# A change to a kernel

A Trainium2 kernel in raw Bass. Each change is traced through the code before it is run; then its result is given, and at the end why.

## The inputs

From the reference program:

~~~python
kernel_name = 'mk_adj_resnorm_d1_adj_r2_fb7ef5'
~~~

The reference program's inputs, by name, type and shape:

~~~text
x: float32 [128, 128, 384]
adj: float32 [128, 128, 128]
L0_gnn_Wl: float32 [2, 384, 384]
L0_gnn_bl: float32 [2, 384]
L0_gnn_Ws: float32 [2, 384, 384]
L0_gnn_bs: float32 [2, 384]
L0_gnn_Wr: float32 [2, 384, 384]
L0_gnn_br: float32 [2, 384]
L0_gnn_ln_w: float32 [2, 384]
L0_gnn_ln_b: float32 [2, 384]
~~~

## The kernel

This version passes the check below.

~~~python
from contextlib import ExitStack
import concourse.bass as bass
from concourse import mybir
F32 = mybir.dt.float32
F32R = mybir.dt.float32r
ALU = mybir.AluOpType
ACT = mybir.ActivationFunctionType
AX = mybir.AxisListType
P = 128
B = 32
UP, LOW, SELF = range(3)
HI, LO = range(2)
TERMS = [(HI, HI), (LO, HI), (HI, LO)]
NEGMAX, EXPSUM, ADJSUM, DENOM, DIAG, COLS = range(6)
ATTN_EPS = 1e-10
GNN_EPS = 1e-12
OUT_EPS = 1e-5
MOST = 3.4e38
def graph_block(nc: bass.Bass, xT: bass.AP, x: bass.AP, adj: bass.AP, WT: bass.AP, bias: bass.AP,
                gain_cols: bass.AP, shift_cols: bass.AP, gain_row: bass.AP, shift_row: bass.AP, out: bass.AP):
    G, N, D = x.shape
    C = D // P
    assert N == P and D == C * P and G % 4 == 0 and G >= 16
    SCALE = float(D) ** -0.5
    FIRST, LAST = 8, G - 4
    UNROLL = 4
    END = G + 5
    with ExitStack() as ctx:
        def sb(name, shape, dtype=F32):
            return ctx.enter_context(nc.sbuf_tensor(name, shape, dtype))
        def bank(name, shape):
            return ctx.enter_context(nc.psum_tensor(name, shape, F32))
        def sem(name):
            return ctx.enter_context(nc.semaphore(name))
        w_raw = sb("w_raw", [P, 2, 3, C, D])
        w = sb("w", [P, 2, 3, 2, C, D], F32R)
        bias_all = sb("bias_all", [P, 2, 3, D])
        gain1 = sb("gain1", [P, C])
        shift1 = sb("shift1", [P, C])
        gain2 = sb("gain2", [P, D])
        shift2 = sb("shift2", [P, D])
        ident = sb("ident", [P, P])
        ident_r = sb("ident_r", [P, P], F32R)
        sides = sb("sides", [P, 2, P])
        neg_half = sb("neg_half", [P, 1])
        xt_raw = sb("xt_raw", [P, 2, C, N])
        xn = sb("xn", [P, 2, D])
        adj_tile = [sb("adj_layer1", [P, 2, N]), sb("adj_layer2", [P, 2, N])]
        hT = [sb("hT_layer1", [P, 2, 2, C, N], F32R), sb("hT_layer2", [P, 2, 2, C, N], F32R)]
        cross = [sb(f"cross{k}", [P, N], F32R) for k in (1, 2)]
        U = [sb(f"scores{k}", [P, N]) for k in (1, 2)]
        A = [sb(f"attn{k}", [P, N]) for k in (1, 2)]
        diag_scratch = [sb(f"diag_scratch{k}", [P, N]) for k in (1, 2)]
        AT = [sb(f"attnT{k}", [P, 2, N]) for k in (1, 2)]
        AT_split = [sb(f"attnT_split{k}", [P, 2, 2, N], F32R) for k in (1, 2)]
        A_blocks = sb("attn_blocks", [P, 2, 2, N])
        AT_whole = sb("attnT_whole", [P, 2, N])
        rows_blocks = sb("rows_blocks", [P, D])
        rowsT = sb("rowsT", [P, C, N])
        proj = [sb(f"proj{k}", [P, 3, D]) for k in (1, 2)]
        proj_split = [sb(f"proj_split{k}", [P, 2, 2, D], F32R) for k in (1, 2)]
        gathered = sb("gathered", [P, D])
        normed = sb("normed", [P, D])
        stats6 = sb("stats6", [P, 3, 6])
        rows = [sb(f"rows{k}", [P, 4, COLS]) for k in (1, 2)]
        y = sb("y", [P, D])
        moments = sb("moments", [P, 3, 2])
        neg_mean = sb("neg_mean", [P, 3])
        eps_units = [sb(f"eps_units{k}", [P, 4]) for k in (1, 2)]
        veps = sb("veps", [P, 3])
        rstd = sb("rstd", [P, 3])
        nbias = sb("nbias", [P, 3])
        o = sb("o", [P, 2, D])
        p_proj = bank("p_proj", [P, 3, 512])
        p_gather = [bank("p_gather1", [P, 512]), bank("p_gather2", [P, 512])]
        p_score = [bank("p_score1", [P, 4, N]), bank("p_score2", [P, 4, N])]
        E = [p_score[0][:, 2, :], p_score[1][:, 2, :]]
        p_rows = bank("p_rows", [P, 4, N])
        p_attnT = p_rows[:, 3, :]
        ident_p = [p_score[0][:, 3, :], p_score[1][:, 3, :]]
        attn_mem = [nc.dram_tensor(f"attn_mem_{slot}", (P, 2, N), F32, kind="Internal").ap() for slot in range(2)]
        rows_mem = [nc.dram_tensor(f"rows_mem_{slot}", (P, D), F32, kind="Internal").ap() for slot in range(2)]
        def home(k, b):
            return p_gather[0] if k == 0 or isinstance(b, int) and b == G - 1 else p_gather[1]
        def ctx_rows(k, b):
            return gathered[:] if k == 0 else home(k, b)[:, 0:D]
        relu_T = p_rows[:, 0:C, :]
        s_w = [[sem(f"s_w{k}_{name}") for name in ("up", "low", "self")] for k in (1, 2)]
        s_bias = [sem("s_bias1"), sem("s_bias2")]
        s_const = sem("s_const")
        s_xt = [sem("s_xt_even"), sem("s_xt_odd")]
        s_xn = [sem("s_xn_even"), sem("s_xn_odd")]
        s_adj = [[sem("s_adj1_even"), sem("s_adj1_odd")], [sem("s_adj2_even"), sem("s_adj2_odd")]]
        s_out = [sem("s_out_even"), sem("s_out_odd")]
        s_attn_out = [sem("s_attn_out_even"), sem("s_attn_out_odd")]
        s_attn_in = [sem("s_attn_in_even"), sem("s_attn_in_odd")]
        s_rows_out = [sem("s_rows_out_even"), sem("s_rows_out_odd")]
        s_rows_in = [sem("s_rows_in_even"), sem("s_rows_in_odd")]
        s_setup = sem("s_setup")
        s_ident_r = sem("s_ident_r")
        s_ident_p = sem("s_ident_p")
        s_w_hi = [[sem(f"s_w_hi{k}_{name}") for name in ("up", "low", "self")] for k in (1, 2)]
        s_w_lo = [sem("s_w_lo1"), sem("s_w_lo2")]
        def per_layer(name):
            return [sem(f"{name}1"), sem(f"{name}2")]
        s_hi = per_layer("s_hi")
        s_lo = per_layer("s_lo")
        s_parts = per_layer("s_parts")
        s_score = per_layer("s_score")
        s_cross = per_layer("s_cross")
        s_negmax = per_layer("s_negmax")
        s_exp = per_layer("s_exp")
        s_attn = per_layer("s_attn")
        s_diag = per_layer("s_diag")
        s_denom2 = per_layer("s_denom2")
        s_attn_blocks = per_layer("s_attn_blocks")
        s_attnT = sem("s_attnT")
        s_side = per_layer("s_side")
        s_side_hi = per_layer("s_side_hi")
        s_side_lo = per_layer("s_side_lo")
        s_proj = per_layer("s_proj")
        s_self = per_layer("s_self")
        s_biased = per_layer("s_biased")
        s_self_biased = per_layer("s_self_biased")
        s_proj_hi = per_layer("s_proj_hi")
        s_proj_lo = per_layer("s_proj_lo")
        s_gather = per_layer("s_gather")
        s_whole = per_layer("s_whole")
        s_stats = per_layer("s_stats")
        s_moments = per_layer("s_moments")
        s_veps = per_layer("s_veps")
        s_rstd = per_layer("s_rstd")
        s_nbias = sem("s_nbias")
        s_normed = sem("s_normed")
        s_rows_blocks = sem("s_rows_blocks")
        s_normedT = sem("s_normedT")
        s_relu = sem("s_relu")
        s_scaled = sem("s_scaled")
        s_shifted = sem("s_shifted")
        s_y = sem("s_y")
        s_y_stats = sem("s_y_stats")
        s_y_moments = sem("s_y_moments")
        s_y_rstd = sem("s_y_rstd")
        s_y_nbias = sem("s_y_nbias")
        s_y_veps = sem("s_y_veps")
        s_o = sem("s_o")
        def live(i, b):
            return not isinstance(i, int) or 0 <= b < G
        def done(eng, s, b):
            if not isinstance(b, int) or b >= 0:
                eng.wait_ge(s, b + 1)
        def moved(eng, pair, b, slot):
            if not isinstance(b, int) or b >= 0:
                eng.wait_ge(pair[slot], (b - slot) * 8 + 16)
        def attn_moves(i, slot):
            return (i - slot) * 8 + (16 if slot == 1 else 0)
        def direct(i, k, b):
            return isinstance(i, int) and (0 <= b < 2 if k == 0 else G - 2 <= b < G)
        def direct_rows(i, b):
            return isinstance(i, int) and b == G - 1
        def attn_layers(i):
            first = 0 if live(i, i + 1) and not direct(i, 0, i + 1) else 1
            last = 2 if live(i, i - 3) and not direct(i, 1, i - 3) else 1
            return first, last
        def done_apart(eng, s, b):
            count = b + 1 if isinstance(b, int) else eng.snap(b + 1)
            eng.wait_ge(s_setup, 5)
            eng.wait_ge(s, count)
        def low_projections(op, eng, k, b):
            done(eng, s_proj_hi[k], b)
            op.tensor_tensor(proj_split[k][:, LO], proj[k][:, UP:LOW + 1, :],
                             proj_split[k][:, HI].bitcast(F32), ALU.subtract).then_inc(s_proj_lo[k], 1)
        def last_graph(i):
            return isinstance(i, int) and i == G + 2
        def draining(i):
            return isinstance(i, int) and i >= G
        def by_vector(i, k, b):
            return isinstance(i, int) and (0 <= b < 2 if k == 0 else G - 2 <= b < G)
        def run(eng, iteration):
            for i in range(FIRST):
                iteration(i, i % 2)
            with eng.Fori(FIRST, LAST - UNROLL + 1, UNROLL) as i:
                for n in range(UNROLL):
                    iteration(i + n, n % 2)
            for i in range(LAST, END):
                iteration(i, i % 2)
        def row_slot(k, b, slot):
            return slot + 2 if k == 1 and isinstance(b, int) and b >= G - 2 else slot
        def col(k, b, slot, which):
            return rows[k][:, row_slot(k, b, slot), which:which + 1]
        def units(k, b, slot):
            slot = row_slot(k, b, slot)
            return eps_units[k][:, slot:slot + 1]
        block = ctx.enter_context(nc.Block())
        @block.sync
        def _(sp):
            for b in (0, 1, 2):
                if b == 2:
                    done(sp, s_lo[0], 0)
                sp.dma_start(xt_raw[:, b % 2], xT[b]).then_inc(s_xt[b % 2], 16)
                if b == 0:
                    for which in range(3):
                        sp.dma_start(w_raw[:, 0, which], WT[0, :, which]).then_inc(s_w[0][which], 16)
                if b < 2:
                    sp.dma_start(adj_tile[0][:, b], adj[b]).then_inc(s_adj[0][b], 16)
                if b == 1:
                    sp.dma_start(bias_all[:, 0], bias[0].partition_broadcast(P)).then_inc(s_bias[0], 16)
                    for which in range(3):
                        sp.dma_start(w_raw[:, 1, which], WT[1, :, which]).then_inc(s_w[1][which], 16)
                    sp.dma_start(bias_all[:, 1], bias[1].partition_broadcast(P)).then_inc(s_bias[1], 16)
                    sp.dma_start(gain1[:], gain_cols).then_inc(s_const, 16)
                    sp.dma_start(shift1[:], shift_cols).then_inc(s_const, 16)
                    sp.dma_start(gain2[:], gain_row.partition_broadcast(P)).then_inc(s_const, 16)
                    sp.dma_start(shift2[:], shift_row.partition_broadcast(P)).then_inc(s_const, 16)
            def store_attn(i, slot):
                first, last = attn_layers(i)
                if first == 0:
                    sp.wait_ge(s_attn_blocks[0], i)
                elif last == 2:
                    sp.wait_ge(s_attn_blocks[1], i - 2)
                if first < last:
                    sp.dma_start(attn_mem[slot][:, first:last], A_blocks[:, slot, first:last]).then_inc(
                        s_attn_out[slot], 16)
            def load_attn(i, slot):
                first, last = attn_layers(i)
                if first == last:
                    return
                sp.wait_ge(s_attn_out[slot], attn_moves(i, slot))
                blocks = attn_mem[slot].rearrange("(r a) k (s b) -> s a k r b", a=B, b=B)
                for s in range(4):
                    sp.dma_start(AT_whole[s * B:(s + 1) * B, first:last, :].rearrange("a k (r b) -> a k r b", b=B),
                                 blocks[s][:, first:last]).then_inc(s_attn_in[slot], 16)
            def store_rows(b, slot):
                done(sp, s_rows_blocks, b)
                sp.dma_start(rows_mem[slot], rows_blocks[:]).then_inc(s_rows_out[slot], 16)
            def load_rows(i, b, slot):
                sp.wait_ge(s_rows_out[slot], (b - slot) * 8 + 16)
                blocks = rows_mem[slot].rearrange("(r a) (c s b) -> s a c r b", a=B, b=B, c=C)
                for s in range(4):
                    if s == 3 and live(i, i):
                        sp.wait_ge(s_side[0], i + 1)
                    sp.dma_start(rowsT[s * B:(s + 1) * B, :, :].rearrange("a c (r b) -> a c r b", b=B),
                                 blocks[s]).then_inc(s_rows_in[slot], 16)
            done(sp, s_diag[0], 0)
            sp.dma_start(adj_tile[0][:, 0], adj[2]).then_inc(s_adj[0][0], 16)
            def iteration(i, p):
                q = 1 - p
                if live(i, i + 3):
                    done(sp, s_lo[0], i + 1)
                    sp.dma_start(xt_raw[:, q], xT[i + 3]).then_inc(s_xt[q], 16)
                if live(i, i - 1):
                    done(sp, s_attn[1], i - 3)
                    sp.dma_start(adj_tile[1][:, q], adj[i - 1]).then_inc(s_adj[1][q], 16)
                if live(i, i - 1) and not direct_rows(i, i - 1):
                    store_rows(i - 1, q)
                store_attn(i, p)
                if live(i, i - 3):
                    done(sp, s_y, i - 5)
                    sp.dma_start(xn[:, q], x[i - 3]).then_inc(s_xn[q], 16)
                if live(i, i - 1) and not direct_rows(i, i - 1):
                    load_rows(i, i - 1, q)
                if draining(i) and live(i, i - 4):
                    done(sp, s_side[1], i - 4)
                load_attn(i, p)
                if live(i, i + 3):
                    done(sp, s_attn[0], i + 1)
                    sp.dma_start(adj_tile[0][:, q], adj[i + 3]).then_inc(s_adj[0][q], 16)
                if live(i, i - 5):
                    done(sp, s_o, i - 5)
                    sp.dma_start(out[i - 5], o[:, q]).then_inc(s_out[q], 16)
            run(sp, iteration)
            moved(sp, s_out, G - 2, 0)
            moved(sp, s_out, G - 1, 1)
        @block.tensor
        def _(pe):
            def score_step(k, slot, n):
                return nc.tensor.matmul(p_score[k][:, HI:LO + 1, :], hT[k][:, slot, HI, n, :],
                                        hT[k][:, slot, HI:LO + 1, n, :], start=(n == 0), stop=(n == C - 1))
            def project_step(k, slot, which, n):
                c, (mv, st) = n // 3, TERMS[n % 3]
                return nc.tensor.matmul(p_proj[:, which, 0:D], hT[k][:, slot, st, c, :],
                                        w[:, k, which, mv, c, :], start=(n == 0), stop=(n == 8))
            def project_and_score(i, k, b, slot, other, b_other, slot_other, b_before, first, last_part,
                                  b_gather=None):
                project, score = live(i, b), live(i, b_other)
                if project:
                    before, b_last = (1 - k, b_before) if live(i, b_before) else (k, b - 1)
                    done(pe, s_biased[before], b_last)
                for n in range(18):
                    if project:
                        if isinstance(b, int) and b == 0 and n % 3 == 0:
                            pe.wait_ge(s_w_lo[k], n // 3 + 1)
                        last = project_step(k, slot, UP + n // 9, n % 9)
                    if score and n == first:
                        done(pe, s_lo[other], b_other)
                        done(pe, s_diag[other], b_other - 1)
                    if score and n >= first and (n - first) % 2 == 0 and (n - first) // 2 < C:
                        step = score_step(other, slot_other, (n - first) // 2)
                        if (n - first) // 2 == C - 1:
                            step.then_inc(s_parts[other], 1)
                    if b_gather is not None and n == 16:
                        gather(k, b_gather)
                    if score and n == last_part:
                        done(pe, s_cross[other], b_other)
                        nc.tensor.matmul(p_score[other][:, HI, :], cross[other][:], ident_r[:], start=False,
                                         stop=True, skip_group_check=True).then_inc(s_score[other], 1)
                if project:
                    last.then_inc(s_proj[k], 1)
                    if direct(i, k, b):
                        done(pe, s_attn[k], b)
                        if k == 1:
                            done(pe, s_lo[1], G - 1)
                        nc.tensor.transpose(p_attnT, A[k][:], ident[:]).then_inc(s_attnT, 1)
                    done(pe, s_self_biased[before], b_last)
                    if isinstance(b, int) and b == 0:
                        pe.wait_ge(s_w_lo[k], 3 * C)
                    for n in range(9):
                        last = project_step(k, slot, SELF, n)
                    last.then_inc(s_self[k], 1)
            def gather(k, b):
                done(pe, s_side_lo[k], b)
                done(pe, s_proj_lo[k], b)
                if k == 0:
                    done(pe, s_whole[0], b - 1)
                elif isinstance(b, int) and b == G - 1:
                    done(pe, s_whole[0], b)
                else:
                    done(pe, s_y, b - 1)
                for side in (UP, LOW):
                    for n, (mv, st) in enumerate(TERMS):
                        last = nc.tensor.matmul(home(k, b)[:, 0:D], AT_split[k][:, st, side, :],
                                                proj_split[k][:, mv, side, :],
                                                start=(side == UP and n == 0), stop=(side == LOW and n == 2))
                last.then_inc(s_gather[k], 1)
            pe.wait_ge(s_setup, 5)
            pe.wait_ge(s_ident_r, 1)
            pe.wait_ge(s_ident_p, 2)
            project_and_score(-1, 1, -4, 1, 0, 0, 0, -1, 0, 14)
            def iteration(i, p):
                q = 1 - p
                if isinstance(i, int) and i == 0:
                    project_and_score(0, 0, 0, 0, 0, G, 0, -4, 0, 14)
                    project_and_score(0, 1, -3, 1, 0, 1, 1, 0, 0, 14)
                    gather(0, 0)
                    return
                if draining(i):
                    if last_graph(i):
                        project_and_score(i, 1, i - 3, q, 1, G, 0, i, 0, 14, i - 4)
                        return
                    project_and_score(i, 1, i - 3, q, 1, i - 2, p, i, 10, 17)
                    if live(i, i - 1):
                        done(pe, s_normed, i - 1)
                        done(pe, s_lo[1], i - 2)
                        for c in range(C):
                            last = nc.tensor.transpose(relu_T[:, c, :], normed[:, c * P:(c + 1) * P], ident[:])
                        last.then_inc(s_normedT, 1)
                    if live(i, i - 4):
                        gather(1, i - 4)
                    return
                project_and_score(i, 0, i, p, 0, i + 1, q, i - 4, 0, 14)
                if live(i, i - 4):
                    gather(1, i - 4)
                project_and_score(i, 1, i - 3, q, 1, i - 2, p, i, 0, 14)
                if live(i, i):
                    gather(0, i)
            run(pe, iteration)
        @block.vector
        def _(dve):
            def row_moments(k, b, slot):
                done(dve, s_self_biased[k], b)
                done(dve, s_diag[k], b)
                done(dve, s_gather[k], b)
                nc.vector.scalar_tensor_tensor(
                    out=ctx_rows(k, b), in0=proj[k][:, SELF, :], scalar=col(k, b, slot, DIAG),
                    in1=home(k, b)[:, 0:D], op0=ALU.mult, op1=ALU.add).then_inc(s_whole[k], 1)
                done(dve, s_whole[k], b)
                nc.vector.bn_stats(stats6[:, k], ctx_rows(k, b)).then_inc(s_stats[k], 1)
                done_apart(dve, s_stats[k], b)
                nc.vector.bn_aggr(moments[:, k], stats6[:, k]).then_inc(s_moments[k], 1)
            def row_variance(k, b, slot):
                done(dve, s_moments[k], b)
                done(dve, s_denom2[k], b)
                return nc.vector.tensor_scalar(veps[:, k:k + 1], units(k, b, slot), GNN_EPS,
                                               moments[:, k, 1:2], ALU.mult, ALU.add)
            def normalise_layer1(i, q):
                row_moments(0, i - 1, q)
                row_variance(0, i - 1, q)
                nc.vector.tensor_scalar(neg_mean[:, 0:1], moments[:, 0, 0:1], -1.0, None,
                                        ALU.mult).then_inc(s_veps[0], 1)
            def centre_layer2(i, b):
                if isinstance(i, int) and i == 4:
                    dve.wait_ge(s_const, 64)
                nc.vector.scalar_tensor_tensor(out=ctx_rows(1, b), in0=ctx_rows(1, b), scalar=moments[:, 1, 0:1],
                                               in1=gain2[:], op0=ALU.subtract,
                                               op1=ALU.mult).then_inc(s_scaled, 1)
            def output_rows(i, p):
                b = i - 4
                done(dve, s_rstd[1], b)
                done(dve, s_scaled, b)
                nc.vector.scalar_tensor_tensor(out=ctx_rows(1, b), in0=ctx_rows(1, b), scalar=rstd[:, 1:2],
                                               in1=shift2[:], op0=ALU.mult, op1=ALU.add).then_inc(s_shifted, 1)
                done(dve, s_shifted, b)
                moved(dve, s_xn, b, p)
                done(dve, s_o, b - 1)
                nc.vector.scalar_tensor_tensor(out=y[:], in0=ctx_rows(1, b), scalar=0.0,
                                               in1=xn[:, p, :], op0=ALU.max,
                                               op1=ALU.add).then_inc(s_y, 1)
            def output_moments(b):
                done(dve, s_y, b)
                nc.vector.bn_stats(stats6[:, 2], y[:]).then_inc(s_y_stats, 1)
                done_apart(dve, s_y_stats, b)
                nc.vector.bn_aggr(moments[:, 2], stats6[:, 2]).then_inc(s_y_moments, 1)
                done(dve, s_y_moments, b)
                nc.vector.tensor_scalar(veps[:, 2:3], moments[:, 2, 1:2], OUT_EPS, None, ALU.add)
                nc.vector.tensor_scalar(neg_mean[:, 2:3], moments[:, 2, 0:1], -1.0, None,
                                        ALU.mult).then_inc(s_y_veps, 1)
            def low_rows(b, slot):
                done(dve, s_hi[1], b)
                nc.vector.tensor_tensor(hT[1][:, slot, LO], relu_T, hT[1][:, slot, HI].bitcast(F32),
                                        ALU.subtract).then_inc(s_lo[1], 1)
            def add_bias(k, b, sides_too):
                if isinstance(b, int) and b == 0:
                    dve.wait_ge(s_bias[k], 16)
                if sides_too:
                    done(dve, s_proj[k], b)
                    nc.vector.tensor_tensor(proj[k][:, UP:LOW + 1, :], p_proj[:, UP:LOW + 1, 0:D],
                                            bias_all[:, k, UP:LOW + 1, :], ALU.add).then_inc(s_biased[k], 1)
                else:
                    done(dve, s_self[k], b)
                    nc.vector.tensor_tensor(proj[k][:, SELF, :], p_proj[:, SELF, 0:D],
                                            bias_all[:, k, SELF, :], ALU.add).then_inc(s_self_biased[k], 1)
            def scaled_scores(k, b, slot):
                nc.vector.tensor_tensor_reduce(U[k][:], p_score[k][:, HI, :], cross[k][:].bitcast(F32), -SCALE,
                                               MOST, ALU.add, ALU.min,
                                               col(k, b, slot, NEGMAX)).then_inc(s_negmax[k], 1)
            def mask(i, k, b, slot):
                done(dve, s_exp[k], b)
                moved(dve, s_adj[k], b, slot)
                nc.vector.tensor_tensor_reduce(A[k][:], E[k], adj_tile[k][:, slot, :], 1.0, 0.0, ALU.mult,
                                               ALU.add, col(k, b, slot, ADJSUM)).then_inc(s_attn[k], 1)
                done(dve, s_attn[k], b)
                if not direct(i, k, b):
                    nc.vector.transpose(A_blocks[:, 1 - slot, k], A[k][:]).then_inc(s_attn_blocks[k], 1)
            def diagonal(k, b, slot):
                done(dve, s_attn[k], b)
                nc.vector.tensor_tensor_reduce(diag_scratch[k][:], A[k][:], ident_p[k], 1.0, 0.0, ALU.mult,
                                               ALU.add, col(k, b, slot, DIAG)).then_inc(s_diag[k], 1)
            def block_rows(b):
                done(dve, s_normed, b)
                nc.vector.transpose(rows_blocks[:], normed[:]).then_inc(s_rows_blocks, 1)
            def cut_sides(k, b):
                done(dve, s_side_lo[k], b - 1)
                done(dve, s_attnT, b if k == 0 else b - G + 4)
                nc.vector.tensor_tensor(AT[k][:], p_attnT.unsqueeze(1).broadcast_to([P, 2, N]), sides[:],
                                        ALU.mult).then_inc(s_side[k], 1)
            def low_weights(k, which):
                dve.wait_ge(s_w_hi[k][which], 1)
                nc.vector.tensor_tensor(w[:, k, which, LO], w_raw[:, k, which],
                                        w[:, k, which, HI].bitcast(F32), ALU.subtract).then_inc(s_w_lo[k], C)
            dve.wait_ge(s_setup, 5)
            nc.vector.tensor_copy(ident_r[:], ident[:]).then_inc(s_ident_r, 1)
            for k in range(2):
                nc.vector.tensor_copy(ident_p[k], ident[:]).then_inc(s_ident_p, 1)
            dve.wait_ge(s_ident_p, 2)
            dve.wait_ge(s_w[0][UP], 16)
            for c in range(C):
                nc.vector.tensor_copy(w[:, 0, UP, HI, c], w_raw[:, 0, UP, c]).then_inc(s_w_hi[0][UP], 1)
                dve.wait_ge(s_w_hi[0][UP], c + 1)
                nc.vector.tensor_tensor(w[:, 0, UP, LO, c], w_raw[:, 0, UP, c],
                                        w[:, 0, UP, HI, c].bitcast(F32), ALU.subtract).then_inc(s_w_lo[0], 1)
            low_weights(0, LOW)
            done(dve, s_score[0], 0)
            scaled_scores(0, 0, 0)
            low_weights(0, SELF)
            mask(0, 0, 0, 0)
            diagonal(0, 0, 0)
            def iteration(i, p):
                q = 1 - p
                if draining(i):
                    drain(i, p, q)
                    return
                if live(i, i - 1):
                    normalise_layer1(i, q)
                if live(i, i - 2):
                    low_rows(i - 2, p)
                if live(i, i - 3):
                    mask(i, 1, i - 3, q)
                if isinstance(i, int) and i == 0:
                    add_bias(0, 0, True)
                    cut_sides(0, 0)
                    add_bias(0, 0, False)
                    low_projections(nc.vector, dve, 0, 0)
                if live(i, i + 1):
                    done(dve, s_score[0], i + 1)
                if live(i, i - 3):
                    diagonal(1, i - 3, q)
                if live(i, i + 1):
                    scaled_scores(0, i + 1, q)
                if not isinstance(i, int) or i > 0:
                    add_bias(0, i, True)
                if isinstance(i, int) and i == 1:
                    cut_sides(0, 1)
                if live(i, i - 1):
                    block_rows(i - 1)
                if live(i, i + 1):
                    mask(i, 0, i + 1, q)
                    diagonal(0, i + 1, q)
                if not isinstance(i, int) or i > 0:
                    add_bias(0, i, False)
                if isinstance(i, int) and i == 1:
                    low_projections(nc.vector, dve, 0, 1)
                if live(i, i - 4):
                    row_moments(1, i - 4, p)
                    row_variance(1, i - 4, p).then_inc(s_veps[1], 1)
                    centre_layer2(i, i - 4)
                    output_rows(i, p)
                if live(i, i - 2):
                    done(dve, s_score[1], i - 2)
                if live(i, i - 3):
                    add_bias(1, i - 3, True)
                if live(i, i - 2):
                    scaled_scores(1, i - 2, p)
                if live(i, i - 4):
                    output_moments(i - 4)
                if live(i, i - 3):
                    add_bias(1, i - 3, False)
                if isinstance(i, int) and i in (1, 2):
                    for which in (UP, LOW) if i == 1 else (SELF,):
                        low_weights(1, which)
            def drain(i, p, q):
                if live(i, i - 1):
                    normalise_layer1(i, q)
                if live(i, i - 2):
                    low_rows(i - 2, p)
                if i == G:
                    mask(i, 1, i - 3, q)
                    diagonal(1, i - 3, q)
                if live(i, i - 3):
                    done(dve, s_proj_lo[1], i - 4)
                    add_bias(1, i - 3, True)
                    if direct(i, 1, i - 3):
                        cut_sides(1, i - 3)
                if live(i, i - 2):
                    done(dve, s_score[1], i - 2)
                    scaled_scores(1, i - 2, p)
                    mask(i, 1, i - 2, p)
                    diagonal(1, i - 2, p)
                if by_vector(i, 1, i - 3):
                    low_projections(nc.vector, dve, 1, i - 3)
                if live(i, i - 4):
                    row_moments(1, i - 4, p)
                if live(i, i - 3):
                    add_bias(1, i - 3, False)
                if live(i, i - 4):
                    row_variance(1, i - 4, p).then_inc(s_veps[1], 1)
                    centre_layer2(i, i - 4)
                    output_rows(i, p)
                    output_moments(i - 4)
            run(dve, iteration)
        @block.scalar
        def _(act):
            def cross_scores(k, b):
                done(act, s_parts[k], b)
                nc.scalar.activation(cross[k][:], p_score[k][:, LO, :], ACT.Copy).then_inc(s_cross[k], 1)
            def exponentials(k, b, slot):
                done(act, s_negmax[k], b)
                nc.scalar.activation(E[k], U[k][:], ACT.Exp, bias=col(k, b, slot, NEGMAX),
                                     scale=-1.0, accum_out=col(k, b, slot, EXPSUM)).then_inc(s_exp[k], 1)
            def high_sides(k, b):
                done(act, s_side[k], b)
                done(act, s_gather[k], b - 1)
                nc.scalar.activation(AT_split[k][:, HI], AT[k][:], ACT.Copy).then_inc(s_side_hi[k], 1)
            def high_projections(k, b):
                done(act, s_biased[k], b)
                nc.scalar.activation(proj_split[k][:, HI], proj[k][:, UP:LOW + 1, :],
                                     ACT.Copy).then_inc(s_proj_hi[k], 1)
            def normalise(which, rows_in, rows_out, s_rows):
                nc.scalar.activation(rows_out, rows_in, ACT.Identity, bias=nbias[:, which:which + 1],
                                     scale=rstd[:, which:which + 1]).then_inc(s_rows, 1)
            def relu_rows(i, b, slot):
                if isinstance(i, int) and b == 0:
                    act.wait_ge(s_const, 64)
                done(act, s_lo[1], b - 1)
                if direct_rows(i, b):
                    done(act, s_normedT, 0)
                    rows_in = relu_T
                else:
                    act.wait_ge(s_rows_in[slot], (b - slot) * 32 + 64)
                    rows_in = rowsT[:]
                for c in range(C):
                    last = nc.scalar.activation(relu_T[:, c, :], rows_in[:, c, :], ACT.Relu,
                                                bias=shift1[:, c:c + 1], scale=gain1[:, c:c + 1])
                last.then_inc(s_relu, 1)
            def high_rows(b, slot):
                done(act, s_relu, b)
                done(act, s_self[1], b - 2)
                nc.scalar.activation(hT[1][:, slot, HI], relu_T, ACT.Copy).then_inc(s_hi[1], 1)
            def squared_denominators(k, b, slot):
                done(act, s_attn[k], b)
                nc.scalar.activation(units(k, b, slot), col(k, b, slot, EXPSUM), ACT.Square,
                                     bias=col(k, b, slot, ADJSUM), scale=ATTN_EPS).then_inc(s_denom2[k], 1)
            def finish(i, q):
                moved(act, s_out, i - 7, q)
                done(act, s_y_nbias, i - 5)
                normalise(2, y[:], o[:, q, :], s_o)
            def high_input(b, slot):
                moved(act, s_xt, b, slot)
                done(act, s_self[0], b - 2)
                nc.scalar.activation(hT[0][:, slot, HI], xt_raw[:, slot], ACT.Copy).then_inc(s_hi[0], 1)
            def high_weights(k, which):
                act.wait_ge(s_w[k][which], 16)
                nc.scalar.activation(w[:, k, which, HI], w_raw[:, k, which],
                                     ACT.Copy).then_inc(s_w_hi[k][which], 1)
            high_input(0, 0)
            cross_scores(0, 0)
            high_weights(0, LOW)
            high_weights(0, SELF)
            exponentials(0, 0, 0)
            squared_denominators(0, 0, 0)
            def iteration(i, p):
                q = 1 - p
                if isinstance(i, int) and i == 0:
                    high_input(1, 1)
                if live(i, i - 2):
                    relu_rows(i, i - 2, p)
                if live(i, i + 1) and not (isinstance(i, int) and i == 0):
                    cross_scores(0, i + 1)
                if live(i, i - 2):
                    high_rows(i - 2, p)
                if live(i, i - 4):
                    high_sides(1, i - 4)
                if live(i, i - 1):
                    done(act, s_nbias, i - 1)
                    if not direct_rows(i, i - 1):
                        done(act, s_rows_blocks, i - 2)
                    normalise(0, gathered[:], normed[:], s_normed)
                if isinstance(i, int) and i == 0:
                    high_sides(0, 0)
                    high_projections(0, 0)
                    cross_scores(0, 1)
                if live(i, i + 1):
                    exponentials(0, i + 1, q)
                if live(i, i) and not (isinstance(i, int) and i == 0):
                    high_sides(0, i)
                    high_projections(0, i)
                if live(i, i + 2):
                    high_input(i + 2, p)
                if live(i, i + 1):
                    squared_denominators(0, i + 1, q)
                if live(i, i - 3) and (not draining(i) or i == G):
                    squared_denominators(1, i - 3, q)
                if live(i, i - 5) and not draining(i):
                    finish(i, q)
                if live(i, i - 2):
                    cross_scores(1, i - 2)
                if live(i, i - 3):
                    if draining(i):
                        done(act, s_gather[1], i - 4)
                    high_projections(1, i - 3)
                if live(i, i - 2):
                    exponentials(1, i - 2, p)
                if draining(i) and live(i, i - 2):
                    squared_denominators(1, i - 2, p)
                if live(i, i - 5) and draining(i):
                    finish(i, q)
                if isinstance(i, int) and i == 1:
                    high_weights(1, UP)
                    high_weights(1, LOW)
                if isinstance(i, int) and i == 2:
                    high_weights(1, SELF)
            run(act, iteration)
        @block.gpsimd
        def _(pool):
            def cut_sides(k, b):
                nc.gpsimd.tensor_tensor(AT[k][:], AT_whole[:, k].unsqueeze(1).broadcast_to([P, 2, N]), sides[:],
                                        ALU.mult).then_inc(s_side[k], 1)
            def low_sides(k, b):
                done(pool, s_side_hi[k], b)
                nc.gpsimd.tensor_tensor(AT_split[k][:, LO], AT[k][:], AT_split[k][:, HI].bitcast(F32),
                                        ALU.subtract).then_inc(s_side_lo[k], 1)
            def reciprocal_root(which):
                return nc.gpsimd.tensor_tensor(rstd[:, which:which + 1], veps[:, which:which + 1], neg_half[:],
                                               ALU.pow)
            def negative_bias(which):
                return nc.gpsimd.tensor_tensor(nbias[:, which:which + 1], neg_mean[:, which:which + 1],
                                               rstd[:, which:which + 1], ALU.mult)
            def deviation_layer1(b):
                done(pool, s_veps[0], b)
                reciprocal_root(0).then_inc(s_rstd[0], 1)
                done(pool, s_rstd[0], b)
                negative_bias(0).then_inc(s_nbias, 1)
            def deviation_layer2(b):
                done(pool, s_veps[1], b)
                reciprocal_root(1).then_inc(s_rstd[1], 1)
            def deviation_output(b):
                done(pool, s_y_veps, b)
                reciprocal_root(2).then_inc(s_y_rstd, 1)
                done(pool, s_y_rstd, b)
                negative_bias(2).then_inc(s_y_nbias, 1)
            def low_input(b, slot):
                done(pool, s_hi[0], b)
                nc.gpsimd.tensor_tensor(hT[0][:, slot, LO], xt_raw[:, slot], hT[0][:, slot, HI].bitcast(F32),
                                        ALU.subtract).then_inc(s_lo[0], 1)
            nc.gpsimd.memset(ident[:], 0.0).then_inc(s_setup, 1)
            nc.gpsimd.memset(sides[:], 1.0).then_inc(s_setup, 1)
            nc.gpsimd.memset(neg_half[:], -0.5)
            pool.wait_ge(s_setup, 2)
            nc.gpsimd.affine_select(out=ident[:], in_=ident[:], compare_op=ALU.not_equal, fill=1.0, base=0,
                                    pattern=[[-1, P]], channel_multiplier=1).then_inc(s_setup, 1)
            nc.gpsimd.affine_select(out=sides[:, UP, :], in_=sides[:, UP, :], compare_op=ALU.is_gt, fill=0.0,
                                    base=0, pattern=[[-1, P]], channel_multiplier=1).then_inc(s_setup, 1)
            nc.gpsimd.affine_select(out=sides[:, LOW, :], in_=sides[:, LOW, :], compare_op=ALU.is_gt,
                                    fill=0.0, base=0, pattern=[[1, P]],
                                    channel_multiplier=-1).then_inc(s_setup, 1)
            pool.wait_ge(s_setup, 5)
            low_input(0, 0)
            def iteration(i, p):
                q = 1 - p
                if isinstance(i, int) and i == 0:
                    low_input(1, 1)
                if live(i, i - 4) and not by_vector(i, 1, i - 4):
                    low_projections(nc.gpsimd, pool, 1, i - 4)
                if attn_layers(i - 1)[0] < attn_layers(i - 1)[1]:
                    pool.wait_ge(s_attn_in[q], attn_moves(i - 1, q) * 4)
                if live(i, i - 4) and not direct(i, 1, i - 4):
                    cut_sides(1, i - 4)
                if live(i, i - 1):
                    deviation_layer1(i - 1)
                if live(i, i - 4):
                    low_sides(1, i - 4)
                if live(i, i) and not direct(i, 0, i):
                    cut_sides(0, i)
                if live(i, i - 5):
                    deviation_output(i - 5)
                if live(i, i):
                    low_sides(0, i)
                if live(i, i) and not by_vector(i, 0, i):
                    low_projections(nc.gpsimd, pool, 0, i)
                if live(i, i - 4):
                    deviation_layer2(i - 4)
                if live(i, i + 2):
                    low_input(i + 2, p)
            run(pool, iteration)
def kernel(x, adj, L0_gnn_Wl, L0_gnn_bl, L0_gnn_Ws, L0_gnn_bs, L0_gnn_Wr, L0_gnn_br, L0_gnn_ln_w, L0_gnn_ln_b):
    import numpy as np
    import concourse.bacc as bacc
    from concourse.bass_utils import run_bass_kernel_spmd
    G, N, D = x.shape
    C = D // P
    W = np.stack([L0_gnn_Wl, L0_gnn_Wr, L0_gnn_Ws], axis=1)
    W = W.reshape(2, 3, D, C, P).transpose(0, 4, 1, 3, 2)
    arrays = {
        "xT": np.asarray(x).reshape(G, N, C, P).transpose(0, 3, 2, 1),
        "x": x,
        "adj": adj,
        "WT": W,
        "bias": np.stack([L0_gnn_bl, L0_gnn_br, L0_gnn_bs], axis=1),
        "gain_cols": np.asarray(L0_gnn_ln_w)[0].reshape(C, P).T,
        "shift_cols": np.asarray(L0_gnn_ln_b)[0].reshape(C, P).T,
        "gain_row": np.asarray(L0_gnn_ln_w)[1],
        "shift_row": np.asarray(L0_gnn_ln_b)[1],
    }
    arrays = {name: np.ascontiguousarray(a) for name, a in arrays.items()}
    nc = bacc.Bacc("TRN2", target_bir_lowering=False, num_devices=1)
    args = [nc.dram_tensor(name, a.shape, mybir.dt.from_np(a.dtype), kind="ExternalInput").ap()
            for name, a in arrays.items()]
    args.append(nc.dram_tensor("out", (G, N, D), F32, kind="ExternalOutput").ap())
    graph_block(nc, *args)
    r = run_bass_kernel_spmd(nc, [arrays], core_ids=[0])
    return r.results[0]["out"]
~~~

## The check

Each version is built for the chip and then run in the instruction-level simulator with its race detector on. The run must end, and the outputs must be finite and agree with the reference within bounds. A version can fail by a data race, a semaphore race, a deadlock, NaN or inf, wrong values, a read of memory that it has not written, or a refusal by the build. The simulator fills memory that was never written with NaN and refuses most reads of bytes that still belong to an earlier tile. The race detector takes semaphore waits and drains, with what follows from them, as order. Queue order serves between TensorE's matmuls and transposes, except in the row-tile case below; on another engine it does not order a compute instruction's write after an earlier compute instruction's read, whatever the distance. It also counts as data races, when nothing orders them, two engines on one PSUM bank and 32-partition quadrant, reads included; two matmuls from different row tiles of one tiling mode into one bank and quadrant; and two Pool instructions in which different Q7 cores both read or both write the same 16 partitions, the cores being counted from each operand's start partition. A wait on an engine's compute instruction covers its earlier compute instructions. Most reads of SBUF or PSUM bytes last written under another tensor's name are refused, padding included.

## Change 1, to the kernel above

~~~diff
--- before.py
+++ after.py
@@ -71,6 +71,10 @@
         rstd = sb("rstd", [P, 3])
         nbias = sb("nbias", [P, 3])
         o = sb("o", [P, 2, D])
+        spread = sb("spread", [P, D])
+        y_sum = sb("y_sum", [P, 1])
+        y_squares = sb("y_squares", [P, 1])
+        out_eps = sb("out_eps", [P, 1])
         p_proj = bank("p_proj", [P, 3, 512])
         p_gather = [bank("p_gather1", [P, 512]), bank("p_gather2", [P, 512])]
         p_score = [bank("p_score1", [P, 4, N]), bank("p_score2", [P, 4, N])]
@@ -143,6 +147,10 @@
         s_y_rstd = sem("s_y_rstd")
         s_y_nbias = sem("s_y_nbias")
         s_y_veps = sem("s_y_veps")
+        s_y_sum = sem("s_y_sum")
+        s_y_mean = sem("s_y_mean")
+        s_y_squares = sem("s_y_squares")
+        s_out_eps = sem("s_out_eps")
         s_o = sem("s_o")
         def live(i, b):
             return not isinstance(i, int) or 0 <= b < G
@@ -186,6 +194,8 @@
                 iteration(i, i % 2)
         def row_slot(k, b, slot):
             return slot + 2 if k == 1 and isinstance(b, int) and b >= G - 2 else slot
+        def on_scalar(i, b):
+            return not isinstance(b, int) or 0 <= b < G - 5
         def col(k, b, slot, which):
             return rows[k][:, row_slot(k, b, slot), which:which + 1]
         def units(k, b, slot):
@@ -408,9 +418,9 @@
             def output_moments(b):
                 done(dve, s_y, b)
                 nc.vector.bn_stats(stats6[:, 2], y[:]).then_inc(s_y_stats, 1)
-                done_apart(dve, s_y_stats, b)
+                done_apart(dve, s_y_stats, b - (G - 5))
                 nc.vector.bn_aggr(moments[:, 2], stats6[:, 2]).then_inc(s_y_moments, 1)
-                done(dve, s_y_moments, b)
+                done(dve, s_y_moments, b - (G - 5))
                 nc.vector.tensor_scalar(veps[:, 2:3], moments[:, 2, 1:2], OUT_EPS, None, ALU.add)
                 nc.vector.tensor_scalar(neg_mean[:, 2:3], moments[:, 2, 0:1], -1.0, None,
                                         ALU.mult).then_inc(s_y_veps, 1)
@@ -520,7 +530,7 @@
                     add_bias(1, i - 3, True)
                 if live(i, i - 2):
                     scaled_scores(1, i - 2, p)
-                if live(i, i - 4):
+                if live(i, i - 4) and not on_scalar(i, i - 4):
                     output_moments(i - 4)
                 if live(i, i - 3):
                     add_bias(1, i - 3, False)
@@ -603,6 +613,18 @@
                 moved(act, s_out, i - 7, q)
                 done(act, s_y_nbias, i - 5)
                 normalise(2, y[:], o[:, q, :], s_o)
+            def output_sum(b):
+                done(act, s_y, b)
+                nc.scalar.activation(spread[:], y[:], ACT.Identity, accum_out=y_sum[:]).then_inc(s_y_sum, 1)
+                done(act, s_y_sum, b)
+                nc.scalar.activation(neg_mean[:, 2:3], y_sum[:], ACT.Copy, scale=-1.0 / D).then_inc(s_y_mean, 1)
+            def output_squares(b):
+                done(act, s_y_mean, b)
+                nc.scalar.activation(spread[:], y[:], ACT.Square, bias=neg_mean[:, 2:3],
+                                     accum_out=y_squares[:]).then_inc(s_y_squares, 1)
+                done(act, s_y_squares, b)
+                nc.scalar.activation(veps[:, 2:3], y_squares[:], ACT.Identity, bias=out_eps[:],
+                                     scale=1.0 / D).then_inc(s_y_veps, 1)
             def high_input(b, slot):
                 moved(act, s_xt, b, slot)
                 done(act, s_self[0], b - 2)
@@ -611,6 +633,7 @@
                 act.wait_ge(s_w[k][which], 16)
                 nc.scalar.activation(w[:, k, which, HI], w_raw[:, k, which],
                                      ACT.Copy).then_inc(s_w_hi[k][which], 1)
+            act.wait_ge(s_out_eps, 1)
             high_input(0, 0)
             cross_scores(0, 0)
             high_weights(0, LOW)
@@ -627,6 +650,9 @@
                     cross_scores(0, i + 1)
                 if live(i, i - 2):
                     high_rows(i - 2, p)
+                if live(i, i - 5) and on_scalar(i, i - 5):
+                    output_sum(i - 5)
+                    output_squares(i - 5)
                 if live(i, i - 4):
                     high_sides(1, i - 4)
                 if live(i, i - 1):
@@ -704,6 +730,7 @@
             nc.gpsimd.memset(ident[:], 0.0).then_inc(s_setup, 1)
             nc.gpsimd.memset(sides[:], 1.0).then_inc(s_setup, 1)
             nc.gpsimd.memset(neg_half[:], -0.5)
+            nc.gpsimd.memset(out_eps[:], OUT_EPS).then_inc(s_out_eps, 1)
             pool.wait_ge(s_setup, 2)
             nc.gpsimd.affine_select(out=ident[:], in_=ident[:], compare_op=ALU.not_equal, fill=1.0, base=0,
                                     pattern=[[-1, P]], channel_multiplier=1).then_inc(s_setup, 1)
~~~

### Trace

1. The hunks, in order.
- Four new SBUF tensors: `spread` [P, D], and `y_sum`, `y_squares`, `out_eps`, each [P, 1].
- Four new semaphores: `s_y_sum`, `s_y_mean`, `s_y_squares`, `s_out_eps`.
- `on_scalar(i, b)`: true for a loop-register `b`, or for `0 <= b < G - 5`.
- `output_moments`: the waits on `s_y_stats` and `s_y_moments` use the index `b - (G - 5)`.
- Vector `iteration`: `output_moments(i - 4)` runs only when not `on_scalar`.
- ScalarE gains `output_sum` and `output_squares`: they read `y`, write `spread`, `y_sum`, `y_squares`, `neg_mean[:, 2:3]`, `veps[:, 2:3]`, and increment `s_y_veps`.
- ScalarE preamble: `act.wait_ge(s_out_eps, 1)`.
- ScalarE iteration calls both new functions for `i - 5`, after `high_rows`.
- Pool: `memset(out_eps[:], OUT_EPS).then_inc(s_out_eps, 1)`.

2. Which engine handles which graph? `FIRST, LAST = 8, G - 4`, so the register loop covers i = 8 to G-5. G = 32 serves as the example, and the loop covers i = 8..27.
- ScalarE, b = i-5: static i = 5..7 gives b = 0..2; the loop gives b = 3..22; static i = 28..31 gives b = 23..26; i = 32 gives b = 27, and `27 < 27` is false. ScalarE covers 0..26, which is 0..G-6.
- VectorE, b = i-4: static i = 4..7 and the loop are `on_scalar`; i = 28..30 gives b = 24..26, also skipped; i = 31 gives b = 27, run. `drain` runs b = 28..31.
Every graph has exactly one producer of its output moments.

3. The shifted counts. For b = 27, `b - (G - 5)` = 0, so the waits are `s_y_stats >= 1` and `s_y_moments >= 1` after the first increment of each. For b = 31 the index is 4, the wait is 5, after five increments. `b` is always an int there, so `done_apart` takes the plain branch. The counts agree.

4. `s_y_veps` now has two incrementing engines. Can different increments meet one Pool wait? Pool waits `done(pool, s_y_veps, b)`, that is b+1. ScalarE gives increments 1..27, VectorE 28..32. VectorE's first one follows `output_rows` for b = 27, which waits `done(dve, s_o, 26)`. `finish` for 26 waits `s_y_nbias >= 27`, which Pool raises only after its wait `s_y_veps >= 27`. ScalarE's last increment and Pool's wait on it both precede VectorE's first increment through that chain.

5. Can the new waits deadlock? ScalarE iteration i waits `s_y >= i-4`, raised by `output_rows` in VectorE iteration i-1. What does that instruction need from ScalarE? `s_o` for i-6 comes from `finish` in ScalarE iteration i-1. `mask(i-1, 0, i)` needs `exponentials(0, i)`, also iteration i-1. `s_gather[1]` for i-5 needs `high_sides(1, i-5)`, iteration i-1. From Pool it needs `s_rstd[1]` for i-5 in Pool iteration i-1, which sits behind `deviation_output(i-6)`; that needs ScalarE's `output_squares(i-6)` in iteration i-1, which needs only VectorE iteration i-2. No dependency reaches ScalarE iteration i. In the other direction, Pool iteration i blocks at `deviation_output(i-5)` until ScalarE's `output_squares(i-5)`. ScalarE's earlier work in iteration i is `relu_rows`, `cross_scores(0, i+1)` and `high_rows`. `cross_scores` needs `s_parts[0]`, which needs `s_lo[0]` for i+1 from Pool iteration i-1. `high_rows` needs `s_self[1]` for i-4 from TensorE iteration i-1. None needs Pool iteration i, and the graph stays acyclic.

6. `y`. VectorE writes it with `then_inc(s_y, 1)`; `output_sum` waits `done(act, s_y, b)`. The next write, for b+1, waits `done(dve, s_o, b)`. `s_o` is raised by `finish` on ScalarE, later in the same iteration than the two new reads, and a wait on an engine's compute instruction covers its earlier compute instructions. The overwrite is ordered.

7. `spread`, written twice per graph on ScalarE. First write increments `s_y_sum`; `done(act, s_y_sum, b)` precedes everything after, so the Square write follows it. The Square write increments `s_y_squares`, waited at once, which orders the next graph's Identity write. Nothing reads `spread`.

8. `y_sum` and `y_squares`. Is the accumulator output read stale? The Trainium skill, page "VectorE: DVE Perf Modes", warns that a ScalarE accumulator output used by the next instruction without a semaphore is stale. Here `done(act, s_y_sum, b)` and `done(act, s_y_squares, b)` stand between producer and reader. Write after read: the read of `y_sum` increments `s_y_mean`, waited in `output_squares`. The read of `y_squares` by the Identity increments `s_y_veps`, on which ScalarE never waits directly. Is the next Square write, for b+1, ordered after it? `finish` for b waits `done(act, s_y_nbias, b)`, which follows Pool's wait on `s_y_veps`. For b <= 26, i <= 31 is not draining, so `finish` runs in the same iteration, ahead of iteration i+1. That wait closes it.

9. `neg_mean[:, 2:3]` and `veps[:, 2:3]`. Pool reads `veps` after `s_y_veps`; it reads `neg_mean` later still, and the `neg_mean` write is an earlier ScalarE instruction, covered. ScalarE's own bias read waits `s_y_mean`. The writes for b+1 follow `finish(b)`'s `s_y_nbias` wait, raised by `negative_bias(2)` after `done(pool, s_y_rstd, b)`, so both Pool reads are complete. VectorE's writes for b = 27 follow `s_o` for 26 as in step 4. Columns 0 and 1, which VectorE writes meanwhile, are different bytes.

10. Waits removed with `output_moments` on VectorE: `s_y`, `s_setup`, `s_y_stats`, `s_y_moments`. Did any other access lean on them? The `y` instruction for b reads `ctx_rows(1, b)` in PSUM, `xn`, and writes `y`. TensorE's `gather` waits `done(pe, s_y, b - 1)`, the `xn` load waits `done(sp, s_y, i - 5)`. VectorE's next write to that bank follows `s_gather[1]`, hence `s_y` through TensorE. `moments[:, 1]` read by `centre_layer2` is covered by `done(dve, s_scaled, b)`. `veps[:, 1]` rewrites follow `s_rstd[1]`. `rstd[:, 1]` is rewritten by Pool after `s_veps[1]` for b+1, a later VectorE instruction. `add_bias(1, i-3, False)` overwrites `proj[1][:, SELF]`, whose reader was waited by `done(dve, s_whole[k], b)`. `NEGMAX` and `U[1]` rewrites follow `s_exp` waits in `mask`. All keep their own order.

11. `out_eps`. Pool writes it before any read; `act.wait_ge(s_out_eps, 1)` precedes all ScalarE work. Its memset neighbours write other tensors, all starting at partition 0, so each Q7 core stays on its own 16 partitions. `s_setup` still totals 5.

12. Values and legality. `neg_mean = -sum/D`; Square gives (y - mean)², summed; Identity gives sum/D + 1e-5, the biased variance plus epsilon that LayerNorm needs. The Copy carries an immediate scale and no bias pointer; the bias pointers go with Square and Identity on SBUF fp32 operands. The Trainium skill, page "ScalarE: Activation LUTs", gives square and identity a budget of 1 ULP. Whether `accum_out` starts from zero per instruction is not stated in the skill; `EXPSUM` must be a fresh per-graph sum for the denominators to be right, which implies it does. Growth is about 1.5 KiB per partition (D = 3·128 from `n // 3` over nine steps) and four semaphores; the total is near 110 of 256 on the core, of which some are reserved.

13. Weighing. No race, stall or count mismatch follows from the printed lines. The riskiest new access is ScalarE's rewrite of `y_squares` after its own earlier read, closed by `done(act, s_y_nbias, i - 5)` in `finish`. A smaller risk lies in register use by the extra loop waits. The forecast is a pass.

Verdict before the run: it passes the check (chance of passing: 82 in 100).

### Result

The version passed the check.

## Why change 1 passed

A near version deadlocked:

~~~text
DeadlockException: Deadlock detected!
simulate(): machine quiescent with 24 timeline(s) still parked — deadlock:
  core 0 I-1925: parked on SemWait { wait: SyncWait { sync_type: semaphore, id: 141, ant_name: Some("s_lo2"), wait_mode: sem_ge_imm, wait_value: Some(127), wait_reg: None }, receive_overhead_ns: 12 }
  core 0 I-3017: parked on SemWait { wait: SyncWait { sync_type: semaphore, id: 199, ant_name: Some("s_y_stats"), wait_mode: sem_ge_imm, wait_value: Some(124), wait_reg: None }, receive_overhead_ns: 7 }
[cut]
~~~

From that version to this one:

~~~diff
--- before.py
+++ after.py
@@ -419,7 +419,7 @@
                 done(dve, s_y, b)
                 nc.vector.bn_stats(stats6[:, 2], y[:]).then_inc(s_y_stats, 1)
-                done_apart(dve, s_y_stats, b)
+                done_apart(dve, s_y_stats, b - (G - 5))
                 nc.vector.bn_aggr(moments[:, 2], stats6[:, 2]).then_inc(s_y_moments, 1)
-                done(dve, s_y_moments, b)
+                done(dve, s_y_moments, b - (G - 5))
                 nc.vector.tensor_scalar(veps[:, 2:3], moments[:, 2, 1:2], OUT_EPS, None, ALU.add)
                 nc.vector.tensor_scalar(neg_mean[:, 2:3], moments[:, 2, 0:1], -1.0, None,
~~~

The change leaves `output_moments` on VectorE only for the last five graphs, so `s_y_stats` and `s_y_moments` get their first increment at `b = G - 5` and five increments in all. `done` and `done_apart` wait for index + 1, so the index must count from that graph. The deciding rule comes from the code: `done_apart(dve, s_y_stats, b - (G - 5))` and `done(dve, s_y_moments, b - (G - 5))` wait for 1 to 5, each just after the matching increment.

The near version kept `b`. Its message shows I-3017 parked on `s_y_stats` with `wait_value` 124. That is b + 1 for b = 123, the first graph VectorE handles, which gives G = 128; the semaphore stood at 1. I-1925, parked on `s_lo2` for 127, likely waits for `low_rows` of graph 126, which stands later in the stalled VectorE queue. The `s_y_moments` wait had the same fault but was not reached. In the original kernel the plain `b` was right because `output_moments` ran for every graph from 0.

The riskiest new access, ScalarE's rewrite of `y_squares` after its own read, is ordered by `done(act, s_y_nbias, i - 5)` in `finish`. The chip was not run.

The trace in hindsight. The forecast was right. Step 3 decided it by matching the shifted waits, 1 to 5, to five increments; steps 4 and 8 closed the shared `s_y_veps` and the `y_squares` rewrite. Step 12's "the total is near 110 of 256" on the core holds: recounted, the kernel had 105 semaphores and now has 109. Steps 2 to 4 and 8 rested on the example G = 32; the message implies G = 128, and the argument holds there (ScalarE graphs 0..122, VectorE 123..127). Step 12 inferred that `accum_out` starts afresh; the pass settles that for the simulator, and settles step 13's register doubt for the build.

To carry over. When a step moves to another engine for part of the iteration range, recount every semaphore that only the remaining step increments from the first iteration where it still runs, and check that its waits are shifted by that start.
